# A change to a kernel

A Trainium2 kernel in raw Bass. Each change is traced through the code before it is run; then its result is given, and at the end why.

## The inputs

From the reference program:

~~~python
kernel_name = 'mk_dlrm_tower_d1_rec_r8_a4c6dd'
~~~

The reference program's inputs, by name, type and shape:

~~~text
dense_ctx: float32 [2048, 16]
ids: int32 [2048, 16]
tbl_0: float32 [1000, 16]
tbl_1: float32 [1250, 16]
tbl_2: float32 [125000, 16]
tbl_3: float32 [12500, 16]
tbl_4: float32 [1250, 16]
tbl_5: float32 [1250, 16]
tbl_6: float32 [12500, 16]
tbl_7: float32 [125000, 16]
tbl_8: float32 [12500, 16]
tbl_9: float32 [1000, 16]
tbl_10: float32 [125000, 16]
tbl_11: float32 [12500, 16]
tbl_12: float32 [12500, 16]
tbl_13: float32 [125000, 16]
tbl_14: float32 [125000, 16]
tbl_15: float32 [1000, 16]
r_x0: float32 [2048, 39, 16]
W_top1: float32 [272, 512]
b_top1: float32 [512]
W_top2: float32 [512, 256]
b_top2: float32 [256]
W_top3: float32 [256, 1]
L0_rec_w: float32 [16, 16, 16]
L0_rec_alpha: float32 [624, 16]
L0_rec_hv: float32 [16, 16, 1]
~~~

## The kernel

This version passes the check below.

~~~python
import concourse.bass as bass
from concourse import mybir
from contextlib import ExitStack
F32 = mybir.dt.float32
BF16 = mybir.dt.bfloat16
I32 = mybir.dt.int32
F16 = mybir.dt.float16
ALU = mybir.AluOpType
ACT = mybir.ActivationFunctionType
AX = mybir.AxisListType
P = 128
B = 2048
NT, D = 16, 16
NE = NT * D
F, H, K = 39, 16, 16
NW = 8
N1, N2 = 512, 256
SUB = 2
W = SUB * P
STEPS = B // W
LOOPS = (STEPS - 2) // 2
NXR, NSC = 5, 2
NOH = 6
QUADS = H // 4
PB = 5 * QUADS
HALF = PB // 2
X3 = 3 * F
VOCAB = [1000, 1250, 125000, 12500, 1250, 1250, 12500, 125000, 12500, 1000, 125000, 12500, 12500, 125000, 125000, 1000]
DENSE_PAIRS = [(0, 1), (9, 15)]
DENSE = [t for pair in DENSE_PAIRS for t in pair]
NPAIR, NDENSE = len(DENSE_PAIRS), len(DENSE)
GATHERED = [14, 2, 3, 4, 5, 6, 7, 8, 10, 11, 12, 13]
E_WINDOWS = [[14, 2, 3, 4, 5, 6, 13], [6, 7, 8, 10, 11, 12, 13]]
E_WINDOW_OF = [0, 1, 0]
A_COLS = D * 6
B_COL = GATHERED.index(6) * D
NG = len(GATHERED) * D
VP = 125
CHUNKS = {t: VOCAB[t] // VP for t in DENSE}
CHUNK0 = {t: sum(CHUNKS[v] for v in DENSE[:n]) for n, t in enumerate(DENSE)}
NCH = sum(CHUNKS.values())
NA = 5
WINDOW = [min((NE * f) // F, NE - NW) for f in range(F)]
def meets(tables):
    return [c for c in range(3) if any((WINDOW[f] + i) // D in tables for f in range(16 * c, min(16 * c + 16, F)) for i in range(NW))]
assert sorted(GATHERED + DENSE) == list(range(NT))
assert all(t in E_WINDOWS[E_WINDOW_OF[c]] for t in GATHERED for c in meets([t]))
OH_TERMS = [(c, n) for c in range(3) for n in range(NPAIR) if c in meets(DENSE_PAIRS[n])]
NOT = len(OH_TERMS)
C_ID, C_SE, C_BD, C_ROW = 0, P, 4 * P, 4 * P + K
C_END = C_ROW + NCH
B_SX, B_SO, B_ID = 0, 3 * P, (3 + NOT) * P
B_END = B_ID + P
DG, DD = 4, 4
V_W, V_HV, V_B1 = 0, DD * H, DD * H + DD
V_B2, V_W3 = V_B1 + N1 // P, V_B1 + N1 // P + N2 // P
V_END = V_W3 + N2 // P
def interaction_tower(nc, T, out):
    with ExitStack() as ctx:
        def sb(name, shape, dt=F32):
            return ctx.enter_context(nc.sbuf_tensor(name, shape, dt))
        def sem(name):
            return ctx.enter_context(nc.semaphore(name))
        const = sb("const", [P, C_END])
        ident = const[:, C_ID:C_ID + P]
        sel_e = const[:, C_SE:C_SE + 3 * P].rearrange("p (c r) -> p c r", c=3)
        bd_mask = const[:, C_BD:C_BD + K]
        vocab_row = const[:, C_ROW:C_ROW + NCH]
        const_b = sb("const_b", [P, B_END], BF16)
        sel_x = const_b[:, B_SX:B_SX + 3 * P].rearrange("p (c r) -> p c r", c=3)
        ident_b = const_b[:, B_ID:B_ID + P]
        sel_o = const_b[:, B_SO:B_SO + NOT * P].rearrange("p (t r) -> p t r", t=NOT)
        sel_a = sb("sel_a", [P, NA, DG, DD * 64], BF16)
        small = sb("small", [P, NA + NCH, D])
        small_rest = sb("small_rest", [P, NA + NCH, D])
        small_parts = sb("small_parts", [P, NA + NCH, 4, D], BF16)
        idx_flat = sb("idx_flat", [P, NDENSE * B // P], I32)
        idx_flat16 = sb("idx_flat16", [P, NDENSE * B // P], F16)
        idx = sb("idx", [VP, NDENSE, B], F16)
        onehot = [sb(f"onehot{n}", [VP, B], BF16) for n in range(NOH)]
        oh_t = sb("oh_t", [P, NPAIR, B], BF16)
        oh_now = sb("oh_now", [P, NPAIR, W], BF16)
        al_t = sb("al_t", [P, 3, DD, P])
        vectors = sb("vectors", [P, V_END])
        w_t = vectors[:, V_W:V_W + DD * H].rearrange("p (d h) -> p d h", d=DD)
        hv_t = vectors[:, V_HV:V_HV + DD]
        b1 = vectors[:, V_B1:V_B1 + N1 // P]
        b2 = vectors[:, V_B2:V_B2 + N2 // P]
        w3 = vectors[:, V_W3:V_W3 + N2 // P]
        w_diag = sb("w_diag", [P, DD, H * K])
        c01 = sb("c01", [P, 2, H, 32])
        c2 = sb("c2", [P, H // 2, 32])
        w1 = sb("w1", [P, 2, N1])
        w1d = sb("w1d", [64, N1])
        w2 = sb("w2", [P, N1 // P, N2])
        ids = [sb(f"ids{u}", [P, SUB, NT], I32) for u in range(2)]
        x_in = [sb(f"x_in{u}", [P, SUB, F * H]) for u in range(2)]
        e_nat = [sb(f"e_nat{u}", [P, SUB, NG + D]) for u in range(2)]
        x_parts = sb("x_parts", [P, SUB, H, X3], BF16)
        x_part = [x_parts[:, :, :, n * F:(n + 1) * F] for n in range(3)]
        x_rest = sb("x_rest", [P, SUB, H, F])
        x_t = [sb(f"x_t{u}", [X3, H, W], BF16) for u in range(2)]
        e_t = sb("e_t", [P, 2, W])
        dense_all = sb("dense_all", [64, B])
        dense_t = sb("dense_t", [64, W])
        e_rep = [sb(f"e_rep{u}", [P, 3, W]) for u in range(2)]
        prod = sb("prod", [P, PB, 2 * W])
        z = sb("z", [P, 2, W])
        h1 = sb("h1", [P, N1 // P, W])
        h2 = sb("h2", [P, N2 // P, W])
        y = sb("y", [P, B // P])
        y_t = sb("y_t", [B // P, P])
        xr = [ctx.enter_context(nc.psum_tensor(f"xr{k}", [P, 512], F32)) for k in range(NXR)]
        sc = [ctx.enter_context(nc.psum_tensor(f"sc{k}", [P, 512], F32)) for k in range(NSC)]
        zp = ctx.enter_context(nc.psum_tensor("zp", [P, 512], F32))
        AL_BANK = (zp, xr[4], sc[0])
        C_BANK = (zp[:, 0:256], zp[:, 256:512], xr[4][:, 0:256])
        const_in, vectors_in, mlp_in = sem("const_in"), sem("vectors_in"), sem("mlp_in")
        ids_in = [sem(f"ids_in{u}") for u in range(2)]
        x_loaded = [sem(f"x_loaded{u}") for u in range(2)]
        gathered = [sem(f"gathered{u}") for u in range(2)]
        e_read = [sem(f"e_read{u}") for u in range(2)]
        y_out = sem("y_out")
        yt_mm, yt_ready = sem("yt_mm"), sem("yt_ready")
        y_turn = sem("y_turn")
        turn = sem("turn")
        small_in, idx_in, idx_cast, idx_out = (sem(n) for n in ("small_in", "idx_in", "idx_cast", "idx_out"))
        idx_all = [sem(f"idx_all{n}") for n in range(NDENSE)]
        const_b_in, sel_a_in = sem("const_b_in"), sem("sel_a_in")
        small_hi, small_left, small_mid, small_lo = (sem(n) for n in ("small_hi", "small_left", "small_mid", "small_lo"))
        oh_ready = [sem(f"oh_ready{n}") for n in range(NOH)]
        oh_read = [sem(f"oh_read{n}") for n in range(NOH)]
        oh_kept = sem("oh_kept")
        oh_now_ready = sem("oh_now_ready")
        dense_ready = sem("dense_ready")
        zeroed = sem("zeroed")
        diag_ready = sem("diag_ready")
        al_mm, al_ready = sem("al_mm"), sem("al_ready")
        c_mm, c_ready = sem("c_mm"), sem("c_ready")
        hi_done, rest_done, mid_done, lo_done = sem("hi_done"), sem("rest_done"), sem("mid_done"), sem("lo_done")
        sc_full = [sem(f"sc_full{k}") for k in range(NSC)]
        sc_free = [sem(f"sc_free{k}") for k in range(NSC)]
        xr_full = [sem(f"xr_full{k}") for k in range(NXR)]
        mult = [sem(f"mult{k}") for k in range(NXR)]
        contracted = [sem(f"contracted{a}") for a in range(2)]
        z_ready = sem("z_ready")
        ONE = 1
        MLP_USES = ["a0", "a1", "b0", "b1", "y"]
        NEXT_USES = ["x0", "x1", "x2", "x3", "eT", "e01", "e2"]
        MIXED = ["a0", "a1", "b0", "x0", "x1", "x2", "b1", "x3", "eT", "y", "e01", "e2"]
        ORDER = {"pro": NEXT_USES, "first": MIXED, "mid": MIXED, "last": MLP_USES, "end": MLP_USES}
        PER_STEP = len(MIXED)
        assert PER_STEP % NSC == 0 and PB % NXR == 0 and sorted(MIXED) == sorted(MLP_USES + NEXT_USES)
        PER_XR = PB // NXR
        USES0 = len(NEXT_USES)
        AT = {"pro": 0, "first": USES0, "mid": USES0, "last": USES0 + PER_STEP * (STEPS - 1),
              "end": USES0 + PER_STEP * (STEPS - 1) + len(MLP_USES)}
        def scratch(name, phase, s):
            n = AT[phase] + ORDER[phase].index(name)
            return n % NSC, n // NSC + (PER_STEP // NSC * s if phase == "mid" else 0)
        OH_ORDER = [(t, c) for pair in DENSE_PAIRS for c in range(max(CHUNKS[t] for t in pair)) for t in pair if c < CHUNKS[t]]
        x_dram = T["r_x0"].rearrange("(s j p) f h -> p s j (f h)", p=P, j=SUB)
        ids_dram = T["ids"].rearrange("(s j p) t -> p s j t", p=P, j=SUB)
        idx_dram = nc.dram_tensor("idx16", [NDENSE, B], F16, kind="Internal").ap()
        block = ctx.enter_context(nc.Block())
        @block.sync
        def _(sp):
            def load_ids(s, u):
                sp.dma_start(ids[u][:], ids_dram[:, bass.ds(s, 1)].rearrange("p o j t -> p (o j) t")).then_inc(ids_in[u], 16)
            def load_x(s, u):
                sp.dma_start(x_in[u][:], x_dram[:, bass.ds(s, 1)].rearrange("p o j c -> p (o j) c")).then_inc(x_loaded[u], 16)
            sp.dma_start(idx_flat[:], T["small_ids"].rearrange("t (a n) -> (t a) n", a=P // NDENSE)).then_inc(idx_in, 16)
            load_ids(0, 0)
            sp.dma_start(small[:], T["alpha_and_tables"]).then_inc(small_in, 16)
            sp.dma_start(const[:], T["const"]).then_inc(const_in, 16)
            load_x(0, 0)
            sp.wait_ge(idx_cast, 1)
            sp.dma_start(idx_dram.rearrange("t (a n) -> (t a) n", a=P // NDENSE), idx_flat16[:]).then_inc(idx_out, 16)
            sp.dma_start(const_b[:], T["const_b"]).then_inc(const_b_in, 16)
            sp.wait_ge(idx_out, 16)
            for n in range(NDENSE):
                sp.dma_start(idx[:, n, :], idx_dram[n:n + 1, :].to_broadcast([VP, B])).then_inc(idx_all[n], 16)
            sp.dma_start(vectors[:], T["vectors"]).then_inc(vectors_in, 16)
            sp.dma_start(sel_a[:].rearrange("p m g r -> p (m g r)"), T["sel_a"]).then_inc(sel_a_in, 16)
            load_ids(1, 1)
            load_x(1, 1)
            sp.dma_start(w1[:], T["W_top1_z"]).then_inc(mlp_in, 16)
            sp.dma_start(w2[:], T["W_top2"].rearrange("(c p) n -> p c n", p=P)).then_inc(mlp_in, 16)
            sp.dma_start(w1d[:], T["W_top1_dense"]).then_inc(mlp_in, 16)
            sp.dma_start(dense_all[:], T["dense_ctx_t"]).then_inc(mlp_in, 16)
            def ahead(i, u):
                s = 2 * i + u
                sp.wait_ge(gathered[u], 16 * SUB * len(GATHERED) * (i + 1))
                load_ids(s + 2, u)
                sp.wait_ge(rest_done, s + 1)
                load_x(s + 2, u)
            with sp.Fori(0, STEPS // 2 - 1) as i:
                ahead(i, 0)
                ahead(i, 1)
        MLP = 16 * 4
        @block.gpsimd
        def _(pool):
            with pool.Fori(0, STEPS // 2) as i:
                for u in range(2):
                    pool.wait_ge(ids_in[u], 16 * i + 16)
                    pool.wait_ge(e_read[u], i + ONE)
                    pool.sem_inc(turn, 1)
                    for j in range(SUB):
                        for n, t in enumerate(GATHERED):
                            nc.gpsimd.indirect_dma_start(
                                e_nat[u][:, j, n * D:(n + 1) * D], None, T[f"tbl_{t}"],
                                bass.IndirectOffsetOnAxis(ap=ids[u][:, j, t:t + 1], axis=0)).then_inc(gathered[u], 16)
        @block.scalar
        def _(act):
            def hi(i, u):
                act.wait_ge(x_loaded[u], 16 * i + 16)
                nc.scalar.activation(x_part[0], x_in[u][:].rearrange("p j (f h) -> p j h f", h=H),
                                     ACT.Copy).then_inc(hi_done, 1)
            def mid(s):
                act.wait_ge(rest_done, s + 1)
                nc.scalar.activation(x_part[1], x_rest[:], ACT.Copy).then_inc(mid_done, 1)
            act.sem_inc(z_ready, ONE)
            act.wait_ge(small_in, 16)
            act.wait_ge(zeroed, 3)
            nc.scalar.activation(small_parts[:, :, 0, :], small[:], ACT.Copy).then_inc(small_hi, 1)
            act.wait_ge(small_left, 1)
            nc.scalar.activation(small_parts[:, :, 1, :], small_rest[:], ACT.Copy).then_inc(small_mid, 1)
            hi(0, 0)
            mid(0)
            def copy_al():
                for c in range(2):
                    act.wait_ge(al_mm, c + 1)
                    nc.scalar.activation(al_t[:, c], AL_BANK[c][:].rearrange("p (d r) -> p d r", d=DD), ACT.Copy).then_inc(al_ready, 1)
                act.wait_ge(al_mm, 3)
                al2 = AL_BANK[2][:, 0:DD * 64].rearrange("p (d r) -> p d r", d=DD)
                for half in range(2):
                    nc.scalar.activation(al_t[:, 2, :, 64 * half:64 * half + 64], al2, ACT.Copy).then_inc(al_ready, 1)
            def copy_c():
                act.wait_ge(c_mm, 3)
                act.wait_ge(zeroed, 5)
                for c in range(3):
                    c_ps = C_BANK[c].rearrange("p (q a k) -> p q a k", a=2, k=K)
                    for a in range(2):
                        if c < 2:
                            dst = c01[:, c].rearrange("p (q a) k -> p q a k", a=2)[:, :, a, 16 * a:16 * a + 16]
                            src = c_ps[:, :, a, :]
                        else:
                            dst = c2[64 * a:64 * a + 64, :, 16 * a:16 * a + 16]
                            src = c_ps[64 * a:64 * a + 64, :, a, :]
                        nc.scalar.activation(dst, src, ACT.Copy).then_inc(c_ready, 1)
            def keep(n, banks):
                last = max(k for k in range(NCH) if OH_ORDER[k][0] in DENSE_PAIRS[n])
                act.wait_ge(oh_read[last % NOH], last // NOH + 1)
                for g in banks:
                    nc.scalar.activation(oh_t[:, n, g * 512:(g + 1) * 512], xr[g][:], ACT.Copy).then_inc(oh_kept, 1)
            def dense_slice(s):
                nc.scalar.activation(dense_t[:], dense_all[:, bass.ts(s, W)], ACT.Copy).then_inc(dense_ready, 1)
            def oh_slice(s):
                nc.scalar.activation(oh_now[:], oh_t[:, :, bass.ts(s, W)], ACT.Copy).then_inc(oh_now_ready, 1)
            def empty(name, phase, s, u):
                k, before = scratch(name, phase, s)
                bank, free, m = sc[k], sc_free[k], int(name[1]) if name[0] in "abx" else 0
                act.wait_ge(sc_full[k], before + 1)
                if name == "eT":
                    act.sem_inc(e_read[u], 1)
                    nc.scalar.activation(e_t[:], bank[:].rearrange("p (a n) -> p a n", a=2), ACT.Copy).then_inc(free, 1)
                elif name == "e01":
                    nc.scalar.activation(e_rep[u][:, 0:2, :], bank[:].rearrange("p (a n) -> p a n", a=2), ACT.Copy).then_inc(free, 1)
                elif name == "e2":
                    nc.scalar.activation(e_rep[u][:, 2, :], bank[:, 0:W], ACT.Copy).then_inc(free, 1)
                elif name[0] == "x":
                    nc.scalar.activation(x_t[u][:, 4 * m:4 * m + 4, :], bank[0:X3, :].bitcast(BF16).rearrange("p (h n) -> p h n", h=4),
                                         ACT.Copy).then_inc(free, 1)
                elif name[0] == "a":
                    nc.scalar.activation(h1[:, 2 * m, :], bank[:, 0:W], ACT.Relu, bias=b1[:, 2 * m:2 * m + 1])
                    nc.scalar.activation(h1[:, 2 * m + 1, :], bank[:, W:2 * W], ACT.Relu, bias=b1[:, 2 * m + 1:2 * m + 2]).then_inc(free, 1)
                elif name[0] == "b":
                    nc.scalar.activation(h2[:, m, :], bank[:, 0:W], ACT.Relu, bias=b2[:, m:m + 1]).then_inc(free, 1)
                else:
                    act.sem_inc(y_turn, 1)
                    done = {"mid": s - 1, "last": STEPS - 2, "end": STEPS - 1}[phase]
                    nc.scalar.activation(y[:, bass.ts(done, SUB)], bank[:, 0:SUB], ACT.Copy).then_inc(free, 1)
            def step(i, s, u, phase):
                if phase != "last":
                    hi(i, 1 - u)
                for name in ORDER[phase]:
                    if name == "a1" and phase != "last":
                        mid(s + 1)
                    if name == "y":
                        act.wait_ge(contracted[1], s + 1 + ONE)
                        nc.scalar.activation(z[:], zp[:].rearrange("p (a n) -> p a n", a=2), ACT.Copy).then_inc(z_ready, 1)
                    if name == "e01":
                        act.wait_ge(mult[(PB - 1) % NXR], PER_XR * s + ONE)
                    if phase == "first" and name in MLP_USES:
                        k, before = scratch(name, phase, s)
                        act.wait_ge(sc_full[k], before + 1)
                        act.sem_inc(sc_free[k], 1)
                    else:
                        empty(name, phase, s, 1 - u)
                    if name == "a1":
                        dense_slice(s)
                        if phase != "last":
                            oh_slice(s + 1)
            for name in NEXT_USES[:4]:
                empty(name, "pro", 0, 0)
            copy_al()
            keep(0, range(4))
            copy_c()
            nc.scalar.activation(oh_now[:, 0, :], oh_t[:, 0, 0:W], ACT.Copy)
            empty("eT", "pro", 0, 0)
            act.wait_ge(oh_read[(NCH - 1) % NOH], (NCH - 1) // NOH + 1)
            nc.scalar.activation(oh_now[:, 1, :], xr[0][:, 0:W], ACT.Copy).then_inc(oh_now_ready, 1)
            keep(1, range(1))
            act.wait_ge(mlp_in, MLP)
            for name in ("e01", "e2"):
                empty(name, "pro", 0, 0)
            step(0, 0, 0, "first")
            with act.Fori(0, LOOPS) as i:
                step(i + 1, 2 * i + 1, 1, "mid")
                step(i + 1, 2 * i + 2, 0, "mid")
            step(0, STEPS - 1, 1, "last")
            for name in ORDER["end"]:
                empty(name, "end", 0, 0)
            act.wait_ge(yt_mm, 1)
            nc.scalar.activation(y_t[:], zp[0:B // P, 0:P], ACT.Copy).then_inc(yt_ready, 1)
            act.wait_ge(yt_ready, 1)
            act.dma_start(out.rearrange("(c p) o -> c (p o)", p=P), y_t[:]).then_inc(y_out, 16)
            act.wait_ge(y_out, 16)
        @block.vector
        def _(dve):
            def rest(i, u, s):
                dve.wait_ge(hi_done, s + 1)
                dve.wait_ge(x_loaded[u], 16 * i + 16)
                nc.vector.tensor_tensor(x_rest[:], x_in[u][:].rearrange("p j (f h) -> p j h f", h=H),
                                        x_part[0], ALU.subtract).then_inc(rest_done, 1)
            def low(u, s):
                dve.wait_ge(mid_done, s + 1)
                nc.vector.tensor_tensor(x_part[2], x_rest[:], x_part[1],
                                        ALU.subtract).then_inc(lo_done, 1)
            def diagonal():
                dve.wait_ge(vectors_in, 16)
                for dd in range(DD):
                    nc.vector.scalar_tensor_tensor(
                        out=w_diag[:, dd].rearrange("p (h k) -> p h k", k=K),
                        in0=w_t[:, dd].rearrange("p (h o) -> p h o", o=1).to_broadcast([P, H, K]), scalar=hv_t[:, dd:dd + 1],
                        in1=bd_mask.rearrange("p (o k) -> p o k", o=1).to_broadcast([P, H, K]), op0=ALU.mult, op1=ALU.mult).then_inc(diag_ready, 1)
            for k in range(NXR):
                dve.sem_inc(mult[k], ONE)
            nc.vector.memset(small_parts[:, :, 3, :], 0.0).then_inc(zeroed, 1)
            for u in range(2):
                nc.vector.memset(e_nat[u][:, :, NG:], 0.0).then_inc(zeroed, 1)
            dve.wait_ge(idx_in, 16)
            nc.vector.tensor_copy(idx_flat16[:], idx_flat[:]).then_inc(idx_cast, 1)
            nc.vector.memset(c01[:], 0.0).then_inc(zeroed, 1)
            nc.vector.memset(c2[:], 0.0).then_inc(zeroed, 1)
            dve.wait_ge(small_hi, 1)
            nc.vector.tensor_tensor(small_rest[:], small[:], small_parts[:, :, 0, :], ALU.subtract).then_inc(small_left, 1)
            dve.wait_ge(small_mid, 1)
            nc.vector.tensor_tensor(small_parts[:, :, 2, :], small_rest[:], small_parts[:, :, 1, :], ALU.subtract).then_inc(small_lo, 1)
            rest(0, 0, 0)
            dve.wait_ge(const_in, 16)
            for n, (t, c) in enumerate(OH_ORDER):
                if c == 0:
                    dve.wait_ge(idx_all[DENSE.index(t)], 16)
                if n >= NOH:
                    dve.wait_ge(oh_read[n % NOH], n // NOH)
                row = CHUNK0[t] + c
                nc.vector.tensor_scalar(onehot[n % NOH][:], idx[:, DENSE.index(t), :], vocab_row[0:VP, row:row + 1], None,
                                        ALU.is_equal).then_inc(oh_ready[n % NOH], 1)
                if n == 1:
                    low(0, 0)
                if n == 9:
                    diagonal()
            dve.wait_ge(oh_read[(NCH - 1) % NOH], (NCH - 1) // NOH + 1)
            for g in range(1, 4):
                nc.vector.tensor_copy(oh_t[:, NPAIR - 1, g * 512:(g + 1) * 512], xr[g][:]).then_inc(oh_kept, 1)
            def step(i, s, u, phase):
                for name in ("e01", "e2"):
                    k, before = scratch(name, "pro", 0) if phase == "first" else scratch(name, "mid", s - 1)
                    dve.wait_ge(sc_free[k], before + 1)
                for b in range(PB):
                    k, q = b % NXR, b // NXR
                    c = (b % 5) // 2
                    dve.wait_ge(xr_full[k], PER_XR * s + q + 1)
                    if b % HALF == 0:
                        dve.wait_ge(contracted[b // HALF], s + ONE)
                    nc.vector.tensor_tensor(prod[:, b, :].rearrange("p (a n) -> p a n", a=2),
                                            xr[k][:].rearrange("p (a n) -> p a n", a=2),
                                            e_rep[u][:, c:c + 1, :].to_broadcast([P, 2, W]), ALU.mult).then_inc(mult[k], 1)
                    if b == 4 and phase != "last":
                        rest(i, 1 - u, s + 1)
                    if b == 9 and phase != "last":
                        low(1 - u, s + 1)
            step(0, 0, 0, "first")
            with dve.Fori(0, LOOPS) as i:
                step(i + 1, 2 * i + 1, 1, "mid")
                step(i + 1, 2 * i + 2, 0, "mid")
            step(0, STEPS - 1, 1, "last")
        @block.tensor
        def _(pe):
            def fill(name, phase, s):
                k, before = scratch(name, phase, s)
                if not (phase == "pro" and before == 0):
                    pe.wait_ge(sc_free[k], before)
                return sc[k], sc_full[k]
            def emptied(name, phase, s):
                k, before = scratch(name, phase, s)
                pe.wait_ge(sc_free[k], before + 1)
            def transpose_x(g, phase, s):
                bank, full = fill(f"x{g}", phase, s)
                for h in range(4):
                    for j in range(SUB):
                        ins = nc.tensor.transpose(bank[0:X3, :].bitcast(BF16)[:, (h * SUB + j) * P:(h * SUB + j + 1) * P],
                                                  x_parts[:, j, 4 * g + h], ident_b)
                ins.then_inc(full, 1)
            def transpose_e(phase, s, u, count):
                pe.wait_ge(gathered[u], 16 * SUB * len(GATHERED) * count)
                bank, full = fill("eT", phase, s)
                for j in range(SUB):
                    first, second = bank[:, j * P:(j + 1) * P], bank[:, (SUB + j) * P:(SUB + j + 1) * P]
                    nc.tensor.transpose(first[0:A_COLS], e_nat[u][:, j, 0:A_COLS], ident)
                    nc.tensor.matmul(first[A_COLS:P], e_nat[u][:, j, NG - D:NG + D], ident, start=True, stop=True)
                    ins = nc.tensor.transpose(second, e_nat[u][:, j, B_COL:B_COL + P], ident)
                ins.then_inc(full, 1)
            def spread_e(phase, s):
                emptied("eT", phase, s)
                for name, chunks in (("e01", (0, 1)), ("e2", (2,))):
                    bank, full = fill(name, phase, s)
                    for c in chunks:
                        terms = [(sel_e[:, c, :], e_t[:, E_WINDOW_OF[c], :])]
                        terms += [(sel_o[:, n, :], oh_now[:, a, :]) for n, (cc, a) in enumerate(OH_TERMS) if cc == c]
                        for n, (sel, e) in enumerate(terms):
                            if c == 0 and n == 1:
                                pe.wait_ge(oh_now_ready, {"pro": 1, "first": 2, "mid": s + 2}[phase])
                            ins = nc.tensor.matmul(bank[:, (c % 2) * W:(c % 2 + 1) * W], sel, e, start=n == 0, stop=n == len(terms) - 1)
                    ins.then_inc(full, 1)
            def spread_x(b, s, u, phase):
                k, q = b % NXR, b // NXR
                if b % 5 == 0:
                    emptied(f"x{b // 5}", *(("pro", 0) if phase == "first" else ("mid", s - 1)))
                pe.wait_ge(mult[k], PER_XR * s + q + ONE)
                h0, r = 4 * (b // 5), b % 5
                if r < 4:
                    h = h0 + 2 * (r % 2)
                    ins = nc.tensor.matmul(xr[k][:], sel_x[0:X3, r // 2, :], x_t[u][0:X3, h:h + 2, :], start=True, stop=True)
                else:
                    for hh in range(2):
                        ins = nc.tensor.matmul(xr[k][64 * hh:64 * hh + 64, :], sel_x[0:X3, 2, 0:64],
                                               x_t[u][0:X3, h0 + hh:h0 + 4:2, :], start=True, stop=True)
                ins.then_inc(xr_full[k], 1)
            def contract(half, s):
                for b in range(HALF * half + HALF - NXR, HALF * half + HALF):
                    pe.wait_ge(mult[b % NXR], PER_XR * s + b // NXR + 1 + ONE)
                if half == 0:
                    pe.wait_ge(z_ready, s + ONE)
                for m in range(5):
                    for q in range(4):
                        base, pp = 5 * (2 * half + q // 2), q % 2
                        pair = 4 * half + q
                        if m < 4:
                            c, a = m // 2, m % 2
                            lhs = c01[:, c, 2 * pair + a, :]
                            rhs = prod[:, base + 2 * c + pp, a * W:(a + 1) * W]
                        else:
                            lhs, rhs = c2[:, pair, :], prod[:, base + 4, pp * W:(pp + 1) * W]
                        ins = nc.tensor.matmul(zp[32 * q:32 * q + 32, half * W:(half + 1) * W], lhs, rhs,
                                               start=m == 0, stop=m == 4)
                ins.then_inc(contracted[half], 1)
            def first_layer(phase, s, done):
                banks = [fill(f"a{g}", phase, s) for g in range(2)]
                pe.wait_ge(dense_ready, done + 1)
                for mm in range(2):
                    part = slice(mm * W, (mm + 1) * W)
                    for g in range(2):
                        nc.tensor.matmul(banks[g][0][:, part], w1d[32 * g:32 * g + 32, (2 * g + mm) * P:(2 * g + mm + 1) * P],
                                         dense_t[32 * g:32 * g + 32, :], start=True, stop=False)
                    if mm == 0:
                        pe.wait_ge(z_ready, done + 1 + ONE)
                    for g in range(2):
                        for a in range(2):
                            ins = nc.tensor.matmul(banks[g][0][:, part], w1[:, a, (2 * g + mm) * P:(2 * g + mm + 1) * P], z[:, a, :],
                                                   start=False, stop=a == 1)
                        if mm == 1:
                            ins.then_inc(banks[g][1], 1)
            def second_layer(m, phase, s):
                bank, full = fill(f"b{m}", phase, s)
                for c in range(N1 // P):
                    if c % 2 == 0:
                        emptied(f"a{c // 2}", phase, s)
                    ins = nc.tensor.matmul(bank[:, 0:W], w2[:, c, m * P:(m + 1) * P], h1[:, c, :], start=c == 0, stop=c == N1 // P - 1)
                ins.then_inc(full, 1)
            def third_layer(phase, s):
                bank, full = fill("y", phase, s)
                emptied("b1", phase, s)
                for j in range(SUB):
                    for c in range(N2 // P):
                        ins = nc.tensor.matmul(bank[:, j:j + 1], h2[:, c, j * P:(j + 1) * P], w3[:, c:c + 1], start=c == 0, stop=c == N2 // P - 1)
                ins.then_inc(full, 1)
            for a in range(2):
                pe.sem_inc(e_read[a], ONE)
                pe.sem_inc(contracted[a], ONE)
            def sum_alpha(m):
                c, half = m // 2, m % 2
                rows = min(P, F * 16 - m * P)
                for g in range(DG):
                    dst = AL_BANK[c][32 * g:32 * g + 32, 0:DD * (P if c < 2 else 64)].rearrange("p (d r) -> p d r", d=DD)
                    for part in range(3):
                        ins = nc.tensor.matmul(dst[:, :, 64 * half:64 * half + 64],
                                               small_parts[0:rows, m, part:part + 2, :].rearrange("p a k -> p (a k)"),
                                               sel_a[0:rows, m, g].rearrange("p (d r) -> p d r", d=DD), start=part == 0, stop=part == 2)
                if half == 1 or m == NA - 1:
                    ins.then_inc(al_mm, 1)
            def sum_c(c):
                for dd in range(DD):
                    ins = nc.tensor.matmul(C_BANK[c], al_t[:, c, dd, :], w_diag[:, dd, :], start=dd == 0, stop=dd == DD - 1)
                ins.then_inc(c_mm, 1)
            def lookup(n0, n1):
                for n in range(n0, n1):
                    t, c = OH_ORDER[n]
                    pair = DENSE.index(t) // 2
                    side = DENSE.index(t) % 2
                    pe.wait_ge(oh_ready[n % NOH], n // NOH + 1)
                    if pair > 0 and c == 0:
                        pe.wait_ge(oh_kept, 4 * pair)
                    for g in range(4):
                        ins = nc.tensor.matmul(xr[g][64 * side:64 * side + 64, :], small_parts[0:VP, NA + CHUNK0[t] + c].rearrange("p a d -> p (a d)"),
                                               onehot[n % NOH][:, g * 512:(g + 1) * 512], start=c == 0, stop=c == CHUNKS[t] - 1)
                    ins.then_inc(oh_read[n % NOH], 1)
            pe.wait_ge(zeroed, 5)
            pe.wait_ge(small_lo, 1)
            at_x, at_al, at_c, at_e = {3: 0, 4: 1, 5: 2, 6: 3}, {8: 0, 9: 1, 10: 2, 11: 3, 12: 4}, {20: 0, 22: 1, 24: 2}, 26
            assert CHUNKS[DENSE[0]] + CHUNKS[DENSE[1]] <= min(at_c)
            for n in range(NCH):
                lookup(n, n + 1)
                if n in at_x:
                    if at_x[n] == 0:
                        pe.wait_ge(const_b_in, 16)
                        pe.wait_ge(lo_done, 1)
                    transpose_x(at_x[n], "pro", 0)
                if n in at_al:
                    if at_al[n] == 0:
                        pe.wait_ge(sel_a_in, 16)
                    if at_al[n] == NA - 1:
                        emptied("x2", "pro", 0)
                    sum_alpha(at_al[n])
                if n in at_c:
                    if at_c[n] == 0:
                        pe.wait_ge(al_ready, 4)
                        pe.wait_ge(diag_ready, DD)
                    sum_c(at_c[n])
                if n == at_e:
                    pe.wait_ge(const_in, 16)
                    transpose_e("pro", 0, 0, 1)
            spread_e("pro", 0)
            pe.wait_ge(oh_kept, 4 * NPAIR)
            pe.wait_ge(c_ready, 6)
            pe.wait_ge(mlp_in, MLP)
            def step(i, s, u, phase):
                after = {4: ["a"], 9: ["b0"], 14: ["C0", "x0"], 15: ["x1"], 17: ["x2", "b1"], 18: ["x3"],
                         19: ["eT", "C1", "y", "e"]}
                for b in range(PB):
                    spread_x(b, s, u, phase)
                    for piece in after.get(b, []):
                        if piece[0] == "C":
                            contract(int(piece[1]), s)
                        elif piece in MLP_USES + ["a"]:
                            if phase == "first":
                                for use in ["a0", "a1"] if piece == "a" else [piece]:
                                    _, full = fill(use, phase, s)
                                    pe.sem_inc(full, 1)
                            elif piece == "a":
                                first_layer(phase, s, s - 1)
                            elif piece == "y":
                                third_layer(phase, s)
                            else:
                                second_layer(int(piece[1]), phase, s)
                        elif phase == "last":
                            continue
                        elif piece[0] == "x":
                            pe.wait_ge(lo_done, s + 2)
                            transpose_x(int(piece[1]), phase, s)
                        elif piece == "eT":
                            transpose_e(phase, s, 1 - u, i + 1)
                        else:
                            spread_e(phase, s)
            step(0, 0, 0, "first")
            with pe.Fori(0, LOOPS) as i:
                step(i + 1, 2 * i + 1, 1, "mid")
                step(i + 1, 2 * i + 2, 0, "mid")
            step(0, STEPS - 1, 1, "last")
            first_layer("end", 0, STEPS - 1)
            for m in range(2):
                second_layer(m, "end", 0)
            third_layer("end", 0)
            emptied("y", "end", 0)
            nc.tensor.transpose(zp[0:B // P, 0:P], y[:], ident).then_inc(yt_mm, 1)
def shape_constants():
    import numpy as np
    con, conb = np.zeros((P, C_END), np.float32), np.zeros((P, B_END), np.float32)
    sel = np.zeros((P, NA, DG, DD, 64), np.float32)
    con[:, C_ID:C_ID + P] = np.eye(P)
    conb[:, B_ID:B_ID + P] = np.eye(P)
    for f in range(F):
        c = f // 16
        for row0 in ([8 * (f - 16 * c)] if c < 2 else [8 * (f - 32), 64 + 8 * (f - 32)]):
            for i in range(NW):
                row, at = row0 + i, WINDOW[f] + i
                t, d = at // D, at % D
                for part in range(3):
                    conb[part * F + f, B_SX + c * P + row] = 1
                if t in DENSE:
                    n = OH_TERMS.index((c, DENSE.index(t) // 2))
                    for part in range(3):
                        conb[64 * (DENSE.index(t) % 2) + D * part + d, B_SO + n * P + row] = 1
                else:
                    rows = E_WINDOWS[E_WINDOW_OF[c]]
                    con[rows.index(t) * D + d, C_SE + c * P + row] = 1
        m, f8 = f // 8, f % 8
        for i in range(NW):
            for j in range(16):
                for d in range(D):
                    if (256 * f + 16 * j + d) // F == WINDOW[f] + i:
                        sel[16 * f8 + j, m, d // DD, d % DD, 8 * f8 + i] = 1
    for g in range(DG):
        for k in range(K):
            con[32 * g + k, C_BD + k] = 1
    for t in DENSE:
        for c in range(CHUNKS[t]):
            con[:VP, C_ROW + CHUNK0[t] + c] = np.arange(VP) * CHUNKS[t] + c
    return con, conb.astype(mybir.dt.np(BF16)), sel.reshape(P, -1).astype(mybir.dt.np(BF16))
def laid_out(inputs):
    import numpy as np
    a = {name: np.asarray(v) for name, v in inputs.items()}
    small = np.zeros((P, NA + NCH, D), np.float32)
    alpha = a["L0_rec_alpha"]
    for m in range(NA):
        rows = alpha[m * P:(m + 1) * P]
        small[:len(rows), m] = rows
    for t in DENSE:
        small[:VP, NA + CHUNK0[t]:NA + CHUNK0[t] + CHUNKS[t]] = a[f"tbl_{t}"].reshape(VP, CHUNKS[t], D)
    vectors = np.zeros((P, V_END), np.float32)
    for g in range(DG):
        cols = slice(DD * g, DD * g + DD)
        vectors[32 * g:32 * g + K, V_W:V_W + DD * H] = a["L0_rec_w"][:, :, cols].transpose(0, 2, 1).reshape(K, DD * H)
        vectors[32 * g:32 * g + K, V_HV:V_HV + DD] = a["L0_rec_hv"][:, cols, 0]
    for at, name in ((V_B1, "b_top1"), (V_B2, "b_top2"), (V_W3, "W_top3")):
        cols = a[name].reshape(-1, P).T
        vectors[:, at:at + cols.shape[1]] = cols
    w1 = a["W_top1"][0:NE].reshape(K, 2, H // 2, N1).transpose(2, 0, 1, 3).reshape(P, 2, N1)
    dense, w1_dense = np.zeros((2, 32, B), np.float32), np.zeros((2, 32, N1), np.float32)
    dense[:, :D], w1_dense[:, :D] = a["dense_ctx"].T, a["W_top1"][NE:NE + D]
    return {"alpha_and_tables": small, "vectors": vectors, "W_top1_z": w1, "dense_ctx_t": dense.reshape(64, B),
            "W_top1_dense": w1_dense.reshape(64, N1),
            "small_ids": a["ids"][:, DENSE].T}
def kernel(**inputs):
    import numpy as _np
    import concourse.bacc as _bacc
    from concourse.bass_utils import run_bass_kernel_spmd as _run
    nc = _bacc.Bacc("TRN2", target_bir_lowering=False, num_devices=1)
    arrays, T = {}, {}
    const, const_b, sel_a = shape_constants()
    inputs = {**inputs, **laid_out(inputs), "const": const, "const_b": const_b, "sel_a": sel_a}
    for name in inputs:
        a = _np.ascontiguousarray(inputs[name])
        arrays[f"in_{name}_dram"] = a
        T[name] = nc.dram_tensor(f"in_{name}_dram", a.shape, mybir.dt.from_np(a.dtype), kind="ExternalInput").ap()
    out = nc.dram_tensor("out_0_dram", (B, 1), F32, kind="ExternalOutput").ap()
    interaction_tower(nc, T, out)
    r = _run(nc, [arrays], core_ids=[0])
    return r.results[0]["out_0_dram"]
~~~

## The check

Each version is built for the chip and then run in the instruction-level simulator with its race detector on. The run must end, and the outputs must be finite and agree with the reference within bounds. A version can fail by a data race, a semaphore race, a deadlock, NaN or inf, wrong values, a read of memory that it has not written, or a refusal by the build. The simulator fills memory that was never written with NaN and refuses most reads of bytes that still belong to an earlier tile. The race detector takes semaphore waits and drains, with what follows from them, as order. Queue order serves between TensorE's matmuls and transposes, except in the row-tile case below; on another engine it does not order a compute instruction's write after an earlier compute instruction's read, whatever the distance. It also counts as data races, when nothing orders them, two engines on one PSUM bank and 32-partition quadrant, reads included; two matmuls from different row tiles of one tiling mode into one bank and quadrant; and two Pool instructions in which different Q7 cores both read or both write the same 16 partitions, the cores being counted from each operand's start partition. A wait on an engine's compute instruction covers its earlier compute instructions. Most reads of SBUF or PSUM bytes last written under another tensor's name are refused, padding included.

## Change 1, to the kernel above

~~~diff
--- before.py
+++ after.py
@@ -20,7 +20,7 @@
 STEPS = B // W
 LOOPS = (STEPS - 2) // 2
 NXR, NSC = 5, 2
-NOH = 6
+NOH = 10
 QUADS = H // 4
 PB = 5 * QUADS
 HALF = PB // 2
@@ -77,7 +77,6 @@
         idx_flat = sb("idx_flat", [P, NDENSE * B // P], I32)
         idx_flat16 = sb("idx_flat16", [P, NDENSE * B // P], F16)
         idx = sb("idx", [VP, NDENSE, B], F16)
-        onehot = [sb(f"onehot{n}", [VP, B], BF16) for n in range(NOH)]
         oh_t = sb("oh_t", [P, NPAIR, B], BF16)
         oh_now = sb("oh_now", [P, NPAIR, W], BF16)
         al_t = sb("al_t", [P, 3, DD, P])
@@ -91,7 +90,7 @@
         c01 = sb("c01", [P, 2, H, 32])
         c2 = sb("c2", [P, H // 2, 32])
         w1 = sb("w1", [P, 2, N1])
-        w1d = sb("w1d", [64, N1])
+        w1d = sb("w1d", [D, N1])
         w2 = sb("w2", [P, N1 // P, N2])
         ids = [sb(f"ids{u}", [P, SUB, NT], I32) for u in range(2)]
         x_in = [sb(f"x_in{u}", [P, SUB, F * H]) for u in range(2)]
@@ -101,10 +100,11 @@
         x_rest = sb("x_rest", [P, SUB, H, F])
         x_t = [sb(f"x_t{u}", [X3, H, W], BF16) for u in range(2)]
         e_t = sb("e_t", [P, 2, W])
-        dense_all = sb("dense_all", [64, B])
-        dense_t = sb("dense_t", [64, W])
+        dense_all = sb("dense_all", [D, B])
+        dense_t = sb("dense_t", [D, W])
         e_rep = [sb(f"e_rep{u}", [P, 3, W]) for u in range(2)]
         prod = sb("prod", [P, PB, 2 * W])
+        onehot = [prod[0:VP, 2 * n:2 * n + 2, :].rearrange("p a n -> p (a n)").bitcast(BF16) for n in range(NOH)]
         z = sb("z", [P, 2, W])
         h1 = sb("h1", [P, N1 // P, W])
         h2 = sb("h2", [P, N2 // P, W])
@@ -173,20 +173,24 @@
             load_ids(0, 0)
             sp.dma_start(small[:], T["alpha_and_tables"]).then_inc(small_in, 16)
             sp.dma_start(const[:], T["const"]).then_inc(const_in, 16)
-            load_x(0, 0)
             sp.wait_ge(idx_cast, 1)
             sp.dma_start(idx_dram.rearrange("t (a n) -> (t a) n", a=P // NDENSE), idx_flat16[:]).then_inc(idx_out, 16)
+            load_x(0, 0)
             sp.dma_start(const_b[:], T["const_b"]).then_inc(const_b_in, 16)
             sp.wait_ge(idx_out, 16)
-            for n in range(NDENSE):
+            def load_idx(n):
                 sp.dma_start(idx[:, n, :], idx_dram[n:n + 1, :].to_broadcast([VP, B])).then_inc(idx_all[n], 16)
+            load_idx(0)
+            load_idx(1)
             sp.dma_start(vectors[:], T["vectors"]).then_inc(vectors_in, 16)
             sp.dma_start(sel_a[:].rearrange("p m g r -> p (m g r)"), T["sel_a"]).then_inc(sel_a_in, 16)
+            load_idx(2)
+            load_idx(3)
             load_ids(1, 1)
             load_x(1, 1)
             sp.dma_start(w1[:], T["W_top1_z"]).then_inc(mlp_in, 16)
             sp.dma_start(w2[:], T["W_top2"].rearrange("(c p) n -> p c n", p=P)).then_inc(mlp_in, 16)
-            sp.dma_start(w1d[:], T["W_top1_dense"]).then_inc(mlp_in, 16)
+            sp.dma_start(w1d[:], T["W_top1"][NE:NE + D]).then_inc(mlp_in, 16)
             sp.dma_start(dense_all[:], T["dense_ctx_t"]).then_inc(mlp_in, 16)
             def ahead(i, u):
                 s = 2 * i + u
@@ -365,7 +369,7 @@
                 if n >= NOH:
                     dve.wait_ge(oh_read[n % NOH], n // NOH)
                 row = CHUNK0[t] + c
-                nc.vector.tensor_scalar(onehot[n % NOH][:], idx[:, DENSE.index(t), :], vocab_row[0:VP, row:row + 1], None,
+                nc.vector.tensor_scalar(onehot[n % NOH], idx[:, DENSE.index(t), :], vocab_row[0:VP, row:row + 1], None,
                                         ALU.is_equal).then_inc(oh_ready[n % NOH], 1)
                 if n == 1:
                     low(0, 0)
@@ -466,22 +470,17 @@
                         ins = nc.tensor.matmul(zp[32 * q:32 * q + 32, half * W:(half + 1) * W], lhs, rhs,
                                                start=m == 0, stop=m == 4)
                 ins.then_inc(contracted[half], 1)
-            def first_layer(phase, s, done):
-                banks = [fill(f"a{g}", phase, s) for g in range(2)]
+            def first_layer(g, phase, s, done):
+                bank, full = fill(f"a{g}", phase, s)
                 pe.wait_ge(dense_ready, done + 1)
                 for mm in range(2):
-                    part = slice(mm * W, (mm + 1) * W)
-                    for g in range(2):
-                        nc.tensor.matmul(banks[g][0][:, part], w1d[32 * g:32 * g + 32, (2 * g + mm) * P:(2 * g + mm + 1) * P],
-                                         dense_t[32 * g:32 * g + 32, :], start=True, stop=False)
+                    part, cols = slice(mm * W, (mm + 1) * W), slice((2 * g + mm) * P, (2 * g + mm + 1) * P)
+                    nc.tensor.matmul(bank[:, part], w1d[:, cols], dense_t[:], start=True, stop=False)
                     if mm == 0:
                         pe.wait_ge(z_ready, done + 1 + ONE)
-                    for g in range(2):
-                        for a in range(2):
-                            ins = nc.tensor.matmul(banks[g][0][:, part], w1[:, a, (2 * g + mm) * P:(2 * g + mm + 1) * P], z[:, a, :],
-                                                   start=False, stop=a == 1)
-                        if mm == 1:
-                            ins.then_inc(banks[g][1], 1)
+                    for a in range(2):
+                        ins = nc.tensor.matmul(bank[:, part], w1[:, a, cols], z[:, a, :], start=False, stop=a == 1)
+                ins.then_inc(full, 1)
             def second_layer(m, phase, s):
                 bank, full = fill(f"b{m}", phase, s)
                 for c in range(N1 // P):
@@ -528,8 +527,7 @@
                     ins.then_inc(oh_read[n % NOH], 1)
             pe.wait_ge(zeroed, 5)
             pe.wait_ge(small_lo, 1)
-            at_x, at_al, at_c, at_e = {3: 0, 4: 1, 5: 2, 6: 3}, {8: 0, 9: 1, 10: 2, 11: 3, 12: 4}, {20: 0, 22: 1, 24: 2}, 26
-            assert CHUNKS[DENSE[0]] + CHUNKS[DENSE[1]] <= min(at_c)
+            at_x, at_al, at_c, at_e = {2: 0, 3: 1, 4: 2, 5: 3}, {6: 0, 7: 1, 8: 2, 9: 3, 10: 4}, {13: 0, 15: 1, 17: 2}, 26
             for n in range(NCH):
                 lookup(n, n + 1)
                 if n in at_x:
@@ -556,20 +554,19 @@
             pe.wait_ge(c_ready, 6)
             pe.wait_ge(mlp_in, MLP)
             def step(i, s, u, phase):
-                after = {4: ["a"], 9: ["b0"], 14: ["C0", "x0"], 15: ["x1"], 17: ["x2", "b1"], 18: ["x3"],
+                after = {4: ["a0"], 8: ["a1"], 9: ["b0"], 14: ["C0", "x0"], 15: ["x1"], 17: ["x2", "b1"], 18: ["x3"],
                          19: ["eT", "C1", "y", "e"]}
                 for b in range(PB):
                     spread_x(b, s, u, phase)
                     for piece in after.get(b, []):
                         if piece[0] == "C":
                             contract(int(piece[1]), s)
-                        elif piece in MLP_USES + ["a"]:
+                        elif piece in MLP_USES:
                             if phase == "first":
-                                for use in ["a0", "a1"] if piece == "a" else [piece]:
-                                    _, full = fill(use, phase, s)
-                                    pe.sem_inc(full, 1)
-                            elif piece == "a":
-                                first_layer(phase, s, s - 1)
+                                _, full = fill(piece, phase, s)
+                                pe.sem_inc(full, 1)
+                            elif piece[0] == "a":
+                                first_layer(int(piece[1]), phase, s, s - 1)
                             elif piece == "y":
                                 third_layer(phase, s)
                             else:
@@ -588,7 +585,8 @@
                 step(i + 1, 2 * i + 1, 1, "mid")
                 step(i + 1, 2 * i + 2, 0, "mid")
             step(0, STEPS - 1, 1, "last")
-            first_layer("end", 0, STEPS - 1)
+            for m in range(2):
+                first_layer(m, "end", 0, STEPS - 1)
             for m in range(2):
                 second_layer(m, "end", 0)
             third_layer("end", 0)
@@ -647,10 +645,7 @@
         cols = a[name].reshape(-1, P).T
         vectors[:, at:at + cols.shape[1]] = cols
     w1 = a["W_top1"][0:NE].reshape(K, 2, H // 2, N1).transpose(2, 0, 1, 3).reshape(P, 2, N1)
-    dense, w1_dense = np.zeros((2, 32, B), np.float32), np.zeros((2, 32, N1), np.float32)
-    dense[:, :D], w1_dense[:, :D] = a["dense_ctx"].T, a["W_top1"][NE:NE + D]
-    return {"alpha_and_tables": small, "vectors": vectors, "W_top1_z": w1, "dense_ctx_t": dense.reshape(64, B),
-            "W_top1_dense": w1_dense.reshape(64, N1),
+    return {"alpha_and_tables": small, "vectors": vectors, "W_top1_z": w1, "dense_ctx_t": a["dense_ctx"].T,
             "small_ids": a["ids"][:, DENSE].T}
 def kernel(**inputs):
     import numpy as _np
~~~

### Trace

1. Hunks, in order.
 - `NOH` goes 6 → 10.
 - The `onehot*` tensors go; `onehot[n]` becomes a bf16 view of `prod[0:VP, 2n:2n+2, :]`.
 - `w1d`, `dense_all` and `dense_t` shrink from 64 to 16 partitions.
 - SP: `load_x(0, 0)` moves behind the `idx16` store. The four `idx` loads are split around `vectors` and `sel_a`. `w1d` now loads from `T["W_top1"][NE:NE + D]`.
 - DVE: `onehot[n % NOH]` loses its `[:]`.
 - PE: `first_layer` handles one bank per call, at b=4 (a0) and b=8 (a1).
 - PE: `at_x` starts at 2, `at_al` at 6, and `at_c` becomes {13, 15, 17}. The assert `CHUNKS[DENSE[0]] + CHUNKS[DENSE[1]] <= min(at_c)` is removed.
 - Host: `dense_ctx_t` is a plain transpose.

2. One-hot view shape. `prod` is [128, 20, 512] fp32. Two blocks give 1024 fp32, which is 2048 bf16 = B. Ten views use blocks 0..19, exactly PB. The two blocks are adjacent, so the merge is contiguous. Partitions 0..124 match `idx` [125, 4, 2048]. The bytes are written and read under `prod`, so no name changes between writer and reader. SBUF use falls.

3. One-hot rotation. CHUNKS are 8, 10, 8, 8, so NCH = 34; pair 0 is n = 0..17 and pair 1 is n = 18..33. DVE at n=10 waits `oh_read[0] >= 1`, which lookup 0 gives; at n=33 it waits `oh_read[3] >= 3`, from n = 3, 13, 23. The last waits want `oh_read[3] >= 4`, met by n=33. `keep(0)` has last=17 and waits `oh_read[7] >= 2`, from n = 7 and 17. These counts agree.

4. Can a product overwrite a one-hot that a lookup still reads? In step 0, `contracted` is already 1, so that wait proves nothing. However, `dve.wait_ge(xr_full[k], PER_XR * s + q + 1)` needs a `spread_x` matmul, which PE issues after all lookups, and a wait on an engine's compute instruction covers its earlier compute instructions. The same wait orders the new product after DVE's old one-hot write. `contract` later reads blocks that DVE has written on all 128 partitions. This alias is ordered.

5. SP order. `idx_cast` comes from DVE after `idx_in` and memsets only, so the later `load_x(0, 0)` cannot be part of a cycle. `rest(0,0,0)` waits for it. The one-hots of tables 9 and 15 wait `idx_all[2]` and `idx_all[3]`. `diagonal()` at n=9 waits `vectors_in`, issued before those. `mlp_in` still receives four loads, 64.

6. Dense layer. `w1d[:, cols]` is [16, 128] and `dense_t` is [16, 256], both from partition 0. In one bank, mm=0 opens with start, adds two z matmuls and closes before mm=1 starts, so clearing the bank's bits does no harm. a0 waits `dense_ready >= s`; `dense_slice` of step s-1 gives that count. The next `dense_slice` overwrites `dense_t` only after ACT waited for a1's `sc_full`, which comes behind both readers. Row group 1 is no longer used, so only the row-0 tile and full-height matmuls meet in a bank.

7. Does splitting a0 and a1 deadlock? ACT, between a0 and a1, runs `mid(s + 1)`, which needs DVE `rest` after b=4. DVE b=4 needs PE `spread_x` 4, issued before a0. PE b=5..8 need products 0..3. a1 at b=8 then follows. In "first", the fills and `sem_inc(full, 1)` come in the same order as ACT's waits. There is no cycle.

8. Prologue interleave. x0 at n=2 waits `lo_done >= 1`; DVE issues `low` after one-hot 1, and PE needs only one-hots 0..2 beforehand. x2 and x3 wait for ACT to empty x0 and x1. `sum_alpha(4)` at n=10 writes sc[0] after `emptied("x2")`. At n=13 PE waits `al_ready >= 4` (ACT copies, after `al_mm` 3 from n=10) and `diag_ready >= 4` (DVE after n=9). DVE at n=10 needs only lookup 0. zp and xr[4] are rewritten after the AL copies. This part progresses.

9. What did the removed assert guard? ACT's order is `copy_al()`, `keep(0, range(4))`, `copy_c()`, then `nc.scalar.activation(oh_now[:, 0, :], oh_t[:, 0, 0:W], ACT.Copy)`. `keep` with g=0 writes `oh_t[:, 0, 0:512]`; the last copy reads columns 0..255 of the same row. Both are ScalarE instructions, so which wait stands between the write and the read?

10. The only waits there are in `copy_c`: `act.wait_ge(c_mm, 3)` and `act.wait_ge(zeroed, 5)`. `zeroed` comes from DVE memsets long before. In the earlier code, `c_mm` 3 came at n=24, after PE at n=18 passed `pe.wait_ge(oh_kept, 4 * pair)`, that is `oh_kept >= 4`. That increment comes from the four `keep` copies, so `c_mm` carried their completion back to ACT. The assert, 18 <= 20, kept the sums behind that wait.

11. Now `sum_c(2)` follows lookup 17, before lookup 18 waits `oh_kept`. Its own waits are `al_ready` and `diag_ready`, both older than `keep`. So `c_mm >= 3` can hold while the `keep` writes are unfinished, and nothing tells ACT that they landed. The six `copy_c` activations between are distance, not a wait: their `c_ready` is waited on by PE, not ACT. The Trainium skill's VectorE page says that the DRAIN after every DVE op does not make a same-engine read after write safe, and reports the same staleness for a ScalarE accumulator result used by the next op. Strict FIFO issue is not completion. The check names queue order as serving TensorE only.

12. Do other reads lose the same order? `oh_now[:, 1, :]` reads xr[0] after the `oh_read` wait on lookup 33, which does pass `oh_kept`, but it comes after the exposed copy. Later `oh_slice` reads follow waits on PE work that comes after `oh_kept >= 8`. Only the `oh_now[:, 0, :]` copy is exposed.

13. Weighing. The alias, the counts, the dense layer and the progress checks hold. The finding is an unordered write and read of `oh_t[:, 0, 0:256]` on ScalarE, on every schedule, because no chain exists. Values would probably still be right in the simulator, so the detector is what should report it. The remaining doubt is whether it counts a read several ScalarE instructions behind the write. The forecast is a data race.

Verdict before the run: it fails with a data race (chance of passing: 23 in 100).

### Result

The version failed with a data race.

~~~text
RaceCondition: Single-core race (core 0)
READ(oh_t) without proper synchronization with prior op WRITE(oh_t) which is Activation instruction #13, but this READ is only synchronized with Activation instructions through #12.
Prior Instruction I-309 : ACT Activation wait:S[oh_read7]>=2 out=[dt.bfloat16@oh_t_set:[[4096, 128], [1, 512]]] in=[dt.float32@xr0_set:[[512, 128], [1, 512]], 0, 1, 0] func=ActivationFunctionType.Copy  update:S[oh_kept]++1
Current Instruction I-321 : ACT Activation out=[dt.bfloat16@oh_now_set:[[512, 128], [1, 256]]] in=[dt.bfloat16@oh_t_set:[[4096, 128], [1, 256]], 0, 1, 0] func=ActivationFunctionType.Copy 
~~~

## Trying a fix

Steps 9 to 11 found this. I-309 is `keep(0)` writing `oh_t` from `xr0`, Activation #13; I-321 is the `oh_now[:, 0, :]` copy, synchronized only through #12. Waiting for the four `oh_kept` increments just before that copy supplies the order and keeps the earlier `at_c`.

~~~diff
--- before.py
+++ after.py
@@ -311,4 +311,5 @@
             keep(0, range(4))
             copy_c()
+            act.wait_ge(oh_kept, 4)
             nc.scalar.activation(oh_now[:, 0, :], oh_t[:, 0, 0:W], ACT.Copy)
             empty("eT", "pro", 0, 0)
~~~

All four counted increments come from `keep(0)`, already issued, so the wait cannot deadlock and covers the write in I-309. The remaining `oh_kept` increments follow lookup 33, hence PE's own wait for 4 at lookup 18, so they are ordered after the counted ones and make no semaphore race. No space changes. The residual risk is a second fault behind this one, in the `prod` alias or the moved prologue sums; their waits hold when recounted. Chance of passing: 89 in 100.

The patched version passed the check.

The pass confirms that `act.wait_ge(oh_kept, 4)` cures the reported fault, and that no second fault showed in the check; the patched version was not run on a chip. The earlier `at_c` stays. What goes is the overlap of the `oh_now[:, 0, :]` copy with unfinished `keep(0)` copies; it now waits for all four, though it reads only what the first wrote. No other place needs mending, and no other hunk is proven alone.

## Why change 1 failed

The deciding rule comes from the check: on ScalarE, queue order does not order a read after an earlier write; a wait or a drain does, with what follows from it. Before the change, `sum_c(2)` at n=24 ran behind PE's wait on `oh_kept` at n=18, so `c_mm` carried the order to ACT.

Harm on a chip is not run and not settled: nine activations lie between the write and the read.

The trace in hindsight. Steps 9 to 11 decided it and hold: the assert's purpose, the lost `oh_kept` link through `c_mm`, and the exposed copy. Step 13's doubt, whether several ScalarE instructions between write and read matter to the detector, is settled by the message: they do not. The patched version's pass also agrees with steps 3 to 8 on the `prod` alias, the one-hot counts, the dense layer and progress, as far as the check sees.

To carry over. When work is moved earlier on one engine, or an assert on its position is deleted, list the waits it used to stand behind: another engine's wait on its semaphore may have been the only order between that engine's own write and later read.
